# Residual GroupNorm blocks: three 3×3 convolutions and a per-channel GELU MLP

A Trainium2 kernel in raw Bass, and a series of changes to it. Each change is traced through the code, then its result is given.

The kernel runs twelve convolution steps, three layers over four images, with an eight-expert MLP between steps 7 and 8; each step has eight 512-column chunks, taken in four pairs. `scalar` and `gpsimd` normalise an image into high and low fp16 halves in `XN[g % 2]`, `sync` copies boundary rows into `HALO[g % 2]`, and `tensor` sums `centre`, `sides` and `halo` products in a ring of PSUM banks that `vector` adds back into `X`. The `halo` products run one pair behind the `sides` products, so a step's last `halo` pair is issued during the next step's first pair, or on its own after steps 7 and 11. During the MLP the bytes of `HALO` and `XN` hold weights and hidden activations. All order between engines, and between `gpsimd` instructions, comes from explicit semaphores.

## The inputs

The reference program's inputs, by name, type and shape:

~~~text
x: float32 [4, 8, 256, 256]
L0_conv_weight: float32 [8, 8, 3, 3]
L0_conv_bias: float32 [8]
L1_conv_weight: float32 [8, 8, 3, 3]
L1_conv_bias: float32 [8]
L2_conv_w1: float32 [8, 256, 1024]
L2_conv_b1: float32 [8, 1024]
L2_conv_w2: float32 [8, 1024, 256]
L2_conv_b2: float32 [8, 256]
L3_conv_weight: float32 [8, 8, 3, 3]
L3_conv_bias: float32 [8]
~~~

## The kernel

This version passes the check below.

~~~python
from contextlib import ExitStack
import concourse.bass as bass
from concourse import mybir
ALU = mybir.AluOpType
ACT = mybir.ActivationFunctionType
F32 = mybir.dt.float32
F16 = mybir.dt.float16
U32 = mybir.dt.uint32
ds = bass.ds
P = 128
NB, NC, NH, NW = 4, 8, 256, 256
R = 8
W2 = 2
HALF_P = NC * R
NT = NH // R
NJ = NW // W2
IMG = NT * NJ
CH = 512
NCH = IMG // CH
TC = CH // NJ
NPR = NCH // 2
PITCH = NJ + 2
GROUP = 2 * R * W2
EPS = 1e-5
NE, NF = 8, 1024
FT = NF // P
DH = W2
NPAIR = NB // 2
TT = 2 * NT
XS, WS, HS = 64.0, 256.0, 16.0
HK = 48
KH = HK + 1
SIDE, EDGE, CWN = P, P + HALF_P, P + 2 * HALF_P
RING = 5
G_RING = 4
G2_BANK, TR_BANK, STAT_BANK = 4, 6, 5
L3_BANKS = (1, 2, 3, 0, 4)
WARM_UP = 8
RSTD_STEPS = 3
HALO_HALF = 128
SPLIT = NCH // 2
PRODUCTS = ((0, 0), (1, 0), (0, 1))
def pieces(g):
    if g in (0, 8):
        return [(0, 1), (1, 1), (2, 2), (4, 2), (6, 2)]
    return [(i, 2) for i in range(0, NCH, 2)]
PIECES = [(g, i, n) for g in range(12) for i, n in pieces(g)]
PIECE_OF = {(g, i + k): m for m, (g, i, n) in enumerate(PIECES) for k in range(n)}
FIRST_PIECE = {g: PIECE_OF[g, 0] for g in range(12)}
ORDER = [("c", g, i) for g in range(8) for i in range(NCH)]
ORDER += [("y", b, i) for b in range(2) for i in range(NCH)]
for _g in range(8, 12):
    for _k in range(NPR):
        if _g < 10:
            ORDER += [("y", _g - 6, 2 * _k), ("y", _g - 6, 2 * _k + 1)]
        if (_g, _k) != (8, 0):
            _q = NCH * _g + 2 * _k - 2
            ORDER += [("c", _q // NCH, _q % NCH), ("c", _q // NCH, _q % NCH + 1)]
ORDER += [("c", 11, NCH - 2), ("c", 11, NCH - 1)]
X_NEW_AT = {k: n + 1 for n, k in enumerate(ORDER)}
PREPARED = {(g, k): (NCH * (g - 6) + 2 * k, NCH * (g - 6) + 2 * k + 1)
            for g in (6, 7) for k in range(NPR)}
def stat_of_step(g):
    return g if g < 8 else g + 4
def image_of_step(g):
    return g % 4
def bass_program(nc, x, consts, cw, w1, w2, out):
    ctx = ExitStack()
    def at(name, offset, shape, dt):
        return nc.alloc_sbuf_tensor_at(name, shape, dt, offset=offset)
    def sem(name):
        return nc.alloc_semaphore(name)
    base = (nc.sbuf_base + 31) // 32 * 32
    X_OFF = base
    XY_OFF = X_OFF + NB * IMG * 4
    XN_OFF = XY_OFF + NB * IMG * 4
    XN_SLOT = 2 * NT * PITCH * 2
    HALO_OFF = XN_OFF + 2 * XN_SLOT
    CW_OFF = HALO_OFF + 2 * XN_SLOT
    SCR_OFF = CW_OFF + 3 * 2 * CWN * 2
    C_OFF = SCR_OFF + 2 * 2 * CH * 4
    X = at("X", X_OFF, [P, NB * IMG], F32)
    XT = at("XT", XY_OFF, [P, NPAIR, TT, DH, NC, 2, R], F16)
    YT = at("YT", XY_OFF, [P, NPAIR, TT, DH, NC, R], F32)
    XN = [at(f"XN{s}", XN_OFF + s * XN_SLOT, [P, 2, NT, PITCH], F16) for s in range(2)]
    HALO = [at(f"HALO{s}", HALO_OFF + s * XN_SLOT, [P, 2, NT, PITCH], F16) for s in range(2)]
    HID = [at(f"HID{p}", XN_OFF + p * XN_SLOT, [P, 2, FT, CH], F16) for p in range(NPAIR)]
    W1F = at("W1F", HALO_OFF, [P, DH * NF], F32)
    W1S = at("W1S", HALO_OFF + DH * NF * 4, [P, 2, DH * NF], F16)
    W2F = at("W2F", HALO_OFF + XN_SLOT, [P, FT * NW], F32)
    W2S = at("W2S", HALO_OFF + XN_SLOT + FT * NW * 4, [P, 2, FT * NW], F16)
    PRE = at("PRE", XY_OFF + 3 * IMG * 4, [P, NCH, CH], F32)
    PRE3 = at("PRE3", XN_OFF + XN_SLOT, [P, NCH, CH], F32)
    CWF = at("CWF", XY_OFF, [P, 3, CWN], F32)
    CWT = at("CWT", CW_OFF, [P, 2, 3, CWN], F16)
    SCR = at("SCR", SCR_OFF, [P, 2, 2 * CH], F32)
    o = C_OFF
    CONST = at("CONST", o, [P, 2 * P + (FT + DH) * NE], F32); o += (2 * P + (FT + DH) * NE) * 4
    ST = at("ST", o, [P, 4, NCH, 6], F32); o += 4 * NCH * 6 * 4
    MV = at("MV", o, [P, 16, 2], F32); o += 16 * 2 * 4
    SM = at("SM", o, [P, 16, 5], F32); o += 16 * 5 * 4
    SC = at("SC", o, [P, 16, 2], F32); o += 16 * 2 * 4
    RS = at("RS", o, [P, 8], F32); o += 32
    assert o <= nc.sbuf_usable_end, (o, nc.sbuf_usable_end)
    IDF, GRP, BT = CONST[:, 0:P], CONST[:, P:2 * P], CONST[:, 2 * P:]
    HALF = RS[:, 2:3]
    PS = nc.alloc_psum_tensor("PS", [P, 8 * CH], F32)
    def bank(k, p0=0, p1=P):
        if isinstance(k, int):
            return PS[p0:p1, k * CH:(k + 1) * CH]
        return PS[p0:p1, ds(k * CH, CH)]
    def conv_bank(q):
        return q % RING if q < 8 * NCH else L3_BANKS[(q - 8 * NCH) % RING]
    def stat_psum(n, col):
        k = 0 if n == 12 else STAT_BANK
        return PS[:, k * CH + col:k * CH + col + 1]
    def pre(m):
        return PRE[:, m % NCH] if m < 3 * NCH else PRE3[:, m % NCH]
    def xt_part(m, part):
        b, j = m // NCH, m % NCH
        tt = (b % 2) * NT + j * TC
        return XT[:, b // 2, tt:tt + TC, :, :, part, :].rearrange("p t h c r -> p (t h c) r")
    def tr_bank(m):
        return bank(TR_BANK + m % 2).rearrange("p (k r) -> p k r", r=R)
    def yt_part(e, p, dh):
        if isinstance(e, int):
            return YT[:, p, :, dh, e, :]
        return YT[:, p, :, dh, ds(e, 1), :].rearrange("p t e r -> p t (e r)")
    def x_chunk(b, i, n=1):
        return X[:, b * IMG + i * CH:b * IMG + (i + n) * CH]
    x0_in = [sem(f"x0_in{k}") for k in range(4)]
    x1_in = [sem(f"x1_in{k}") for k in range(2)]
    x2_in, x3_in = sem("x2_in"), sem("x3_in")
    cst_in, cw_in = sem("cst_in"), sem("cw_in")
    ones_in = sem("ones_in")
    halo_a = [sem(f"halo_a{s}") for s in range(2)]
    halo_b = [sem(f"halo_b{s}") for s in range(2)]
    w1_in, w2_in = sem("w1_in"), sem("w2_in")
    out_done = sem("out_done")
    half_ok = sem("half_ok")
    pads_ok = [sem(f"pads_ok{s}") for s in range(2)]
    ones_ok = sem("ones_ok")
    zero_ok = [sem(f"zero_ok{s}") for s in range(2)]
    cw_hi, cw_ok = sem("cw_hi"), sem("cw_ok")
    bn_ok = sem("bn_ok")
    mv_ok = sem("mv_ok")
    mean_mm = sem("mean_mm")
    dev_ok = sem("dev_ok")
    spread_ok = sem("spread_ok")
    var_mm = sem("var_mm")
    var_ok = sem("var_ok")
    rstd_ok = sem("rstd_ok")
    norm_ok = sem("norm_ok")
    xn_ok = sem("xn_ok")
    hi_ok = sem("hi_ok")
    lo_ok = sem("lo_ok")
    side_mm = sem("side_mm")
    conv_mm = sem("conv_mm")
    x_new = sem("x_new")
    pre_ok = sem("pre_ok")
    pre_mm = sem("pre_mm")
    xt_hi = sem("xt_hi")
    xt_lo = sem("xt_lo")
    w1_hi, w1_ok = sem("w1_hi"), sem("w1_ok")
    w2_hi, w2_ok = sem("w2_hi"), sem("w2_ok")
    g1_mm = sem("g1_mm")
    gelu_ok = sem("gelu_ok")
    hid_hi, hid_ok = sem("hid_hi"), sem("hid_ok")
    g2_mm = sem("g2_mm")
    yt_ok = sem("yt_ok")
    ty_mm = sem("ty_mm")
    block = ctx.enter_context(nc.Block())
    @block.sync
    def _(sp):
        def load_image(b, t0, t1, signal):
            sp.dma_start(X[:, b * IMG + t0 * NJ:b * IMG + t1 * NJ], x[b][:, t0 * NJ:t1 * NJ]
                         ).then_inc(signal, 16)
        def store_image(b, t0, t1):
            sp.dma_start(out[b][:, t0 * NJ:t1 * NJ], X[:, b * IMG + t0 * NJ:b * IMG + t1 * NJ]
                         ).then_inc(out_done, 16)
        for k in range(4):
            load_image(0, k * NT // 4, (k + 1) * NT // 4, x0_in[k])
        for k in range(2):
            load_image(1, k * NT // 2, (k + 1) * NT // 2, x1_in[k])
        load_image(2, 0, NT, x2_in)
        def shifted_rows(s, rows, p0, p1, by, t0, nt, shift, signal):
            run = (nt - 1) * PITCH + NJ
            src = XN[s][p0:p1:R].rearrange("p k t j -> p k (t j)")
            dst = HALO[s][rows:rows + (p1 - p0 + R - 1) // R].rearrange("p k t j -> p k (t j)")
            f = (t0 + by) * PITCH + 1 + shift
            sp.dma_start(dst[:, :, t0 * PITCH:t0 * PITCH + run], src[:, :, f:f + run]
                         ).then_inc(signal, 16)
        def halo_part(s, t0, t1, signal):
            for below in range(2):
                row = 0 if below else R - 1
                u0, u1 = (t0, min(t1, NT - 1)) if below else (max(t0, 1), t1)
                by = 1 if below else -1
                for half in range(2):
                    to = half * HALF_P
                    shifted_rows(s, to + 16 * below, row, P, by, u0, u1 - u0, 0, signal)
                    w = 1 - half
                    shifted_rows(s, to + 32 + 8 * below, w * HALF_P + row, (w + 1) * HALF_P,
                                 by, u0, u1 - u0, -1 if w == 1 else 1, signal)
        def halos(g):
            s = g % 2
            if g >= 2:
                sp.wait_ge(conv_mm, 2 * NCH * (g - 1))
            sp.wait_ge(pads_ok[s], 1 if g < 8 else 2)
            sp.wait_ge(zero_ok[s], 2 if g < 8 else 4)
            sp.wait_ge(lo_ok, PIECE_OF[g, SPLIT] + 1)
            halo_part(s, 0, NT // 2, halo_a[s])
            sp.wait_ge(lo_ok, PIECE_OF[g, NCH - 1] + 1)
            halo_part(s, NT // 2, NT, halo_b[s])
        def copy_ones():
            for p0 in (HK, HALF_P + HK):
                sp.dma_start(HALO[1][p0:p0 + 1, 0], HALO[0][p0:p0 + 1, 0]).then_inc(ones_in, 16)
        def load_w1(e):
            if e > 0:
                sp.wait_ge(w1_ok, e)
            sp.dma_start(W1F[:], w1[e]).then_inc(w1_in, 16)
        def load_w2(e):
            if e > 0:
                sp.wait_ge(w2_ok, e)
            sp.dma_start(W2F[:], w2[e]).then_inc(w2_in, 16)
        for g in range(8):
            halos(g)
            if g == 0:
                load_image(3, 0, NT, x3_in)
                sp.wait_ge(ones_ok, 2)
                copy_ones()
        sp.wait_ge(conv_mm, 2 * NCH * 7)
        load_w1(0)
        sp.wait_ge(conv_mm, 2 * NCH * 8)
        load_w2(0)
        for e in range(1, NE):
            load_w1(e)
            load_w2(e)
        sp.wait_ge(ones_ok, 4)
        sp.wait_ge(g2_mm, 4 * NE)
        copy_ones()
        for g in range(8, 12):
            halos(g)
            if g >= 9:
                sp.wait_ge(x_new, X_NEW_AT["c", g - 1, NCH - 1])
                store_image(g - 9, 0, NT)
        for i in range(NCH):
            sp.wait_ge(x_new, X_NEW_AT["c", 11, i])
            store_image(NB - 1, TC * i, TC * (i + 1))
        sp.wait_ge(out_done, 16 * (NB - 1 + NCH))
    ONES_BITS = 0x54005400
    @block.gpsimd
    def _(pool):
        def set_ones(nth):
            for k, p0 in enumerate((32, HALF_P + 32)):
                rows = HALO[0][p0:p0 + KH - 32, 0].rearrange("p t j -> p (t j)")
                pool.memset(rows.bitcast(U32), ONES_BITS).then_inc(ones_ok, 1)
                pool.wait_ge(ones_ok, 2 * nth + k + 1)
        def zero_halo(s, nth):
            for k, p0 in enumerate((0, HALF_P)):
                pool.memset(HALO[s][p0:p0 + HK, :, 0:NT:NT - 1], 0.0).then_inc(zero_ok[s], 1)
                pool.wait_ge(zero_ok[s], 2 * nth + k + 1)
        def zero_pads(s, nth):
            pool.memset(XN[s][:, :, :, 0:PITCH:PITCH - 1], 0.0).then_inc(pads_ok[s], 1)
            pool.wait_ge(pads_ok[s], nth + 1)
        def scale_and_bias(n):
            pool.wait_ge(var_ok, 2 * (n + 1))
            r0, t = RS[:, 0:1], RS[:, 1:2]
            pool.tensor_tensor(r0, SM[:, n, 2:3], HALF, ALU.pow).then_inc(rstd_ok, 1)
            pool.wait_ge(rstd_ok, RSTD_STEPS * n + 1)
            pool.tensor_scalar(t, r0, r0, SM[:, n, 4:5], ALU.mult, ALU.mult).then_inc(rstd_ok, 1)
            pool.wait_ge(rstd_ok, RSTD_STEPS * n + 2)
            pool.tensor_scalar(SC[:, n, 0:1], t, 1.5 * XS, r0, ALU.add, ALU.mult
                               ).then_inc(rstd_ok, 1)
            pool.wait_ge(rstd_ok, RSTD_STEPS * n + 3)
            pool.tensor_tensor(SC[:, n, 1:2], SM[:, n, 3:4], SC[:, n, 0:1], ALU.mult
                               ).then_inc(norm_ok, 1)
        def low_part(m):
            g, i, n = PIECES[m]
            pool.wait_ge(xn_ok, m + 1)
            pool.wait_ge(hi_ok, m + 1)
            rows = slice(i * TC, (i + n) * TC)
            pool.tensor_tensor(XN[g % 2][:, 1, rows, 1:NJ + 1],
                               SCR[:, m % 2, 0:n * CH].rearrange("p (t j) -> p t j", j=NJ),
                               XN[g % 2][:, 0, rows, 1:NJ + 1], ALU.subtract).then_inc(lo_ok, 1)
        def low_parts(g):
            for k in range(len(pieces(g))):
                low_part(FIRST_PIECE[g] + k)
        def pre_chunk(m):
            b, j = m // NCH, m % NCH
            if m == 0:
                pool.wait_ge(cw_ok, 1)
            if NCH <= m < 3 * NCH:
                pool.wait_ge(pre_mm, m - NCH + 1)
            if m == 3 * NCH:
                pool.wait_ge(conv_mm, 2 * NCH * 8)
            pool.wait_ge(norm_ok, 8 + b + 1)
            pool.tensor_scalar(pre(m), x_chunk(b, j), SC[:, 8 + b, 0:1], SC[:, 8 + b, 1:2],
                               ALU.mult, ALU.add).then_inc(pre_ok, 1)
        pool.memset(HALF, -0.5).then_inc(half_ok, 1)
        pool.wait_ge(half_ok, 1)
        set_ones(0)
        for s in range(2):
            zero_halo(s, 0)
            zero_pads(s, 0)
        for n in range(4):
            scale_and_bias(n)
            low_parts(n)
        scale_and_bias(4)
        low_parts(4)
        scale_and_bias(5)
        scale_and_bias(6)
        low_parts(5)
        scale_and_bias(7)
        low_parts(6)
        scale_and_bias(8)
        for k in range(NPR):
            pre_chunk(2 * k)
            pre_chunk(2 * k + 1)
            low_part(FIRST_PIECE[7] + k)
        for b in range(1, NB):
            scale_and_bias(8 + b)
            for j in range(NCH):
                pre_chunk(NCH * b + j)
        pool.wait_ge(g1_mm, NE * NPAIR * FT)
        set_ones(1)
        zero_halo(0, 1)
        pool.wait_ge(g2_mm, 4 * (NE - 1) + 2)
        zero_pads(0, 1)
        scale_and_bias(12)
        low_part(FIRST_PIECE[8])
        low_part(FIRST_PIECE[8] + 1)
        pool.wait_ge(g2_mm, 4 * NE)
        zero_halo(1, 1)
        zero_pads(1, 1)
        for k in range(2, len(pieces(8))):
            low_part(FIRST_PIECE[8] + k)
        for g in range(9, 12):
            scale_and_bias(g + 4)
            low_parts(g)
    @block.scalar
    def _(act):
        act.dma_start(CWF[:].rearrange("p l k -> p (l k)"), cw).then_inc(cw_in, 16)
        act.dma_start(CONST[:], consts).then_inc(cst_in, 16)
        act.wait_ge(half_ok, 1)
        act.activation(RS[:, 3:4], HALF, ACT.Gelu)
        def normalise_piece(m):
            g, i, n = PIECES[m]
            s, b, k = g % 2, image_of_step(g), stat_of_step(g)
            src = x_chunk(b, i, n)
            act.activation(XN[s][:, 0, i * TC:(i + n) * TC, 1:NJ + 1],
                           src.rearrange("p (t j) -> p t j", j=NJ), ACT.Identity,
                           bias=SC[:, k, 1:2], scale=SC[:, k, 0:1]).then_inc(hi_ok, 1)
            if m >= 2:
                act.wait_ge(lo_ok, m - 1)
            act.activation(SCR[:, m % 2, 0:n * CH], src, ACT.Identity,
                           bias=SC[:, k, 1:2], scale=SC[:, k, 0:1]).then_inc(xn_ok, 1)
        def slot_free(g):
            act.wait_ge(norm_ok, stat_of_step(g) + 1)
            if g >= 2:
                act.wait_ge(side_mm, 2 * NPR * (g - 1))
                act.wait_ge(halo_a[g % 2], HALO_HALF * (g // 2))
                act.wait_ge(halo_b[g % 2], HALO_HALF * (g // 2))
            if g == 8:
                act.wait_ge(hid_ok, NE * NPAIR * FT)
            if g in (8, 9):
                act.wait_ge(g2_mm, 4 * (NE - 1) + 2 * (g - 7))
        def normalise(g):
            slot_free(g)
            for k in range(len(pieces(g))):
                normalise_piece(FIRST_PIECE[g] + k)
        def xt_high(m):
            act.wait_ge(pre_mm, m + 1)
            act.copy(xt_part(m, 0), tr_bank(m)).then_inc(xt_hi, 1)
        def split_high(src, dst, landed, made, e):
            act.wait_ge(landed, 16 * e + 16)
            act.activation(dst[:, 0], src[:], ACT.Copy, scale=WS).then_inc(made, 1)
        def gelu(e, ft, a):
            act.wait_ge(g1_mm, a + 1)
            act.activation(SCR[:, ft % 2, 0:CH], bank(ft % G_RING), ACT.Gelu,
                           bias=BT[:, ds(e * FT + ft, 1)], scale=1.0 / (XS * WS)
                           ).then_inc(gelu_ok, 1)
        def first_hidden():
            for ft in range(FT):
                if ft == 0:
                    act.wait_ge(lo_ok, FIRST_PIECE[8])
                elif ft >= 2:
                    act.wait_ge(hid_ok, ft - 1)
                gelu(0, ft, ft)
                xt_high(2 * NCH + ft)
                if ft == 3:
                    split_high(W2F, W2S, w2_in, w2_hi, 0)
        def last_hidden(e):
            for ft in range(FT):
                a = e * 16 + FT + ft
                act.wait_ge(hid_ok, a - 1)
                gelu(e, ft, a)
                act.wait_ge(gelu_ok, a + 1)
                act.activation(HID[1][:, 0, ft], SCR[:, ft % 2, 0:CH], ACT.Copy, scale=HS
                               ).then_inc(hid_hi, 1)
        def hidden(e, p):
            for ft in range(FT):
                act.wait_ge(hid_ok, e * 16 + p * FT + (ft - 1))
                gelu(e, ft, e * 16 + p * FT + ft)
        def next_w1(e):
            act.wait_ge(g1_mm, e * 16)
            split_high(W1F, W1S, w1_in, w1_hi, e)
        def result(e, p, dh):
            act.wait_ge(g2_mm, e * 4 + (p * DH + dh + 1))
            act.activation(
                yt_part(e, p, dh),
                bank(G2_BANK + dh).rearrange("p (t r) -> p t r", r=R),
                ACT.Identity, bias=BT[:, ds(e * DH + (NE * FT + dh), 1)],
                scale=1.0 / (HS * WS)).then_inc(yt_ok, 1)
        def results(e):
            for p in range(NPAIR):
                for dh in range(DH):
                    result(e, p, dh)
        act.wait_ge(cst_in, 16)
        for g in range(7):
            normalise(g)
        slot_free(7)
        for k in range(NPR):
            normalise_piece(FIRST_PIECE[7] + k)
            xt_high(2 * k)
            xt_high(2 * k + 1)
        for k in range(NPR):
            xt_high(NCH + 2 * k)
            xt_high(NCH + 2 * k + 1)
            if k == 2:
                split_high(W1F, W1S, w1_in, w1_hi, 0)
        first_hidden()
        for j in range(NCH):
            xt_high(3 * NCH + j)
            if j == NCH // 2:
                result(0, 0, 0)
        result(0, 0, 1)
        hidden(0, 1)
        next_w1(1)
        result(0, 1, 0)
        result(0, 1, 1)
        def expert(e):
            act.wait_ge(g2_mm, e * 4)
            split_high(W2F, W2S, w2_in, w2_hi, e)
            with act.Fori(0, NPAIR) as p:
                hidden(e, p)
        with act.Fori(1, NE - 1) as e:
            expert(e)
            next_w1(e + 1)
            results(e)
        e = NE - 1
        act.wait_ge(g2_mm, e * 4)
        split_high(W2F, W2S, w2_in, w2_hi, e)
        hidden(e, 0)
        result(e, 0, 0)
        result(e, 0, 1)
        last_hidden(e)
        slot_free(8)
        normalise_piece(FIRST_PIECE[8])
        result(e, 1, 0)
        normalise_piece(FIRST_PIECE[8] + 1)
        result(e, 1, 1)
        for k in range(2, len(pieces(8))):
            normalise_piece(FIRST_PIECE[8] + k)
        for g in range(9, 12):
            normalise(g)
    @block.vector
    def _(dve):
        bn_count = [0]
        def stats_chunk(n, src, slot):
            dve.bn_stats(ST[:, n % 4, slot], src).then_inc(bn_ok, 1)
            bn_count[0] += 1
        def aggregate(n):
            dve.wait_ge(bn_ok, bn_count[0])
            dve.bn_aggr(MV[:, n], ST[:, n % 4].rearrange("p c s -> p (c s)")
                        ).then_inc(mv_ok, 1)
        def deviation(n):
            dve.wait_ge(mean_mm, n + 1)
            mean = stat_psum(n, 0)
            dve.tensor_tensor(SM[:, n, 0:1], MV[:, n, 0:1], mean, ALU.subtract
                              ).then_inc(dev_ok, 1)
            dve.tensor_scalar(SM[:, n, 3:4], mean, -1.0, None, ALU.mult).then_inc(dev_ok, 1)
            dve.wait_ge(dev_ok, 2 * n + 2)
            dve.scalar_tensor_tensor(out=SM[:, n, 1:2], in0=SM[:, n, 0:1],
                                     scalar=SM[:, n, 0:1], in1=MV[:, n, 1:2],
                                     op0=ALU.mult, op1=ALU.add).then_inc(spread_ok, 1)
        def variance(n):
            dve.wait_ge(var_mm, n + 1)
            dve.tensor_scalar(SM[:, n, 2:3], stat_psum(n, 1), EPS, None, ALU.add
                              ).then_inc(var_ok, 1)
            dve.tensor_scalar(SM[:, n, 4:5], stat_psum(n, 1), EPS, -0.5 * XS, ALU.add, ALU.mult
                              ).then_inc(var_ok, 1)
        def input_stats(b, i):
            if b == 0:
                dve.wait_ge(x0_in[i // 2], 16)
            elif b == 1:
                dve.wait_ge(x1_in[i // 4], 16)
            else:
                dve.wait_ge(x2_in if b == 2 else x3_in, 16)
            stats_chunk(b, x_chunk(b, i), i)
        def conv_update(g, i):
            q, xc = NCH * g + i, x_chunk(image_of_step(g), i)
            dve.wait_ge(conv_mm, 2 * (q + 1))
            dve.scalar_tensor_tensor(out=xc, in0=bank(conv_bank(q)), scalar=1.0 / (XS * WS),
                                     in1=xc, op0=ALU.mult, op1=ALU.add).then_inc(x_new, 1)
        def conv_stats(g, i):
            dve.wait_ge(x_new, X_NEW_AT["c", g, i])
            stats_chunk(4 + g, x_chunk(image_of_step(g), i), i)
        def xt_low(m):
            dve.wait_ge(xt_hi, m + 1)
            dve.tensor_tensor(xt_part(m, 1), tr_bank(m), xt_part(m, 0), ALU.subtract
                              ).then_inc(xt_lo, 1)
        def mlp_chunk(b, i):
            m = NCH * b + i
            xc = x_chunk(b, i)
            dve.wait_ge(ty_mm, m + 1)
            dve.tensor_tensor(xc, bank(TR_BANK + m % 2), xc, ALU.add).then_inc(x_new, 1)
            dve.wait_ge(x_new, X_NEW_AT["y", b, i])
            stats_chunk(12 + b, xc, i)
        def split_low(src, dst, landed, high, made, e):
            dve.wait_ge(landed, 16 * e + 16)
            dve.wait_ge(high, e + 1)
            dve.scalar_tensor_tensor(out=dst[:, 1], in0=src[:], scalar=WS, in1=dst[:, 0],
                                     op0=ALU.mult, op1=ALU.subtract).then_inc(made, 1)
        dve.wait_ge(cw_in, 16)
        dve.tensor_scalar(CWT[:, 0], CWF[:], WS, None, ALU.mult).then_inc(cw_hi, 1)
        dve.wait_ge(cw_hi, 1)
        dve.scalar_tensor_tensor(out=CWT[:, 1].rearrange("p l k -> p (l k)"),
                                 in0=CWF[:].rearrange("p l k -> p (l k)"), scalar=WS,
                                 in1=CWT[:, 0].rearrange("p l k -> p (l k)"),
                                 op0=ALU.mult, op1=ALU.subtract).then_inc(cw_ok, 1)
        for i in range(NCH):
            input_stats(0, i)
        aggregate(0)
        deviation(0)
        variance(0)
        for i in range(NCH):
            input_stats(1, i)
        aggregate(1)
        deviation(1)
        for g in range(8):
            for i in range(NCH):
                conv_update(g, i)
                if g < 2 and i < NCH // 2:
                    input_stats(g + 2, 2 * i)
                    input_stats(g + 2, 2 * i + 1)
                elif g < 2:
                    conv_stats(0, i - NCH // 2 + g * NCH // 2)
                elif g == 2:
                    conv_stats(1, i)
                    conv_stats(2, i)
                else:
                    conv_stats(g, i)
                if i == 1 and g == 0:
                    variance(1)
                if i == 3 and g < 2:
                    aggregate(g + 2)
                    deviation(g + 2)
                if i == 5 and g < 2:
                    variance(g + 2)
                if i == 1 and g == 2:
                    deviation(4)
                if i == 3 and g == 2:
                    variance(4)
                if i == 1 and g == 3:
                    deviation(5)
                if i == 3 and g == 3:
                    variance(5)
                    deviation(6)
                if i == 5 and g == 3:
                    variance(6)
                if i == 1 and g >= 4:
                    deviation(3 + g)
                if i == 3 and g >= 4:
                    variance(3 + g)
                after = (g, (i + 1) // 2) if i < NCH - 1 else (g + 1, 0)
                if i % 2 and after in PREPARED:
                    for m in PREPARED[after]:
                        xt_low(m)
                if (g, i) == (7, 5):
                    split_low(W1F, W1S, w1_in, w1_hi, w1_ok, 0)
            if g == 1:
                aggregate(4)
            if g == 2:
                aggregate(5)
                aggregate(6)
            if g >= 3:
                aggregate(4 + g)
        def hidden(e, p, extra=None, first=False, high=True):
            if not first:
                dve.wait_ge(g2_mm, e * 4 + (2 * p - 2))
            for ft in range(FT):
                a = e * 16 + (p * FT + ft)
                if high:
                    dve.wait_ge(gelu_ok, a + 1)
                    dve.tensor_scalar(HID[p][:, 0, ft], SCR[:, ft % 2, 0:CH], HS, None, ALU.mult
                                      ).then_inc(hid_hi, 1)
                dve.wait_ge(hid_hi, a + 1)
                dve.scalar_tensor_tensor(out=HID[p][:, 1, ft], in0=SCR[:, ft % 2, 0:CH],
                                         scalar=HS, in1=HID[p][:, 0, ft], op0=ALU.mult,
                                         op1=ALU.subtract).then_inc(hid_ok, 1)
                if extra is not None:
                    extra(ft)
        def next_w1(e):
            split_low(W1F, W1S, w1_in, w1_hi, w1_ok, e)
        def w2_parts(e):
            split_low(W2F, W2S, w2_in, w2_hi, w2_ok, e)
        def in_first(ft):
            xt_low(2 * NCH + ft)
            if ft == 3:
                deviation(11)
            if ft == 5:
                variance(11)
                w2_parts(0)
        hidden(0, 0, in_first, first=True)
        for j in range(NCH):
            xt_low(3 * NCH + j)
        dve.wait_ge(pre_mm, NB * NCH)
        hidden(0, 1, first=True)
        next_w1(1)
        with dve.Fori(1, NE - 1) as e:
            w2_parts(e)
            for p in range(NPAIR):
                hidden(e, p)
            next_w1(e + 1)
        e = NE - 1
        w2_parts(e)
        hidden(e, 0)
        hidden(e, 1, lambda ft: mlp_chunk(0, ft), high=False)
        aggregate(12)
        deviation(12)
        mlp_chunk(1, 0)
        variance(12)
        for i in range(1, NCH):
            mlp_chunk(1, i)
        aggregate(13)
        for g in range(8, 12):
            for k in range(NPR):
                if g < 10:
                    mlp_chunk(g - 6, 2 * k)
                    if (g, k) == (8, 0):
                        deviation(13)
                    mlp_chunk(g - 6, 2 * k + 1)
                    if (g, k) == (8, 1):
                        variance(13)
                    if k == NPR - 1:
                        aggregate(g + 6)
                if (g, k) != (8, 0):
                    q = NCH * g + 2 * k - 2
                    conv_update(q // NCH, q % NCH)
                    conv_update(q // NCH, q % NCH + 1)
                if g < 10 and k == NPR - 1:
                    deviation(g + 6)
                if 8 < g < 11 and k == 0:
                    variance(g + 5)
        conv_update(11, NCH - 2)
        conv_update(11, NCH - 1)
    @block.tensor
    def _(pe):
        def group_mean(n):
            pe.wait_ge(mv_ok, n + 1)
            if n == 12:
                pe.wait_ge(gelu_ok, NE * NPAIR * FT)
            elif n == 13:
                pe.wait_ge(yt_ok, 4 * NE)
            elif n >= 1:
                pe.wait_ge(var_ok, 2 * n)
            pe.matmul(stat_psum(n, 0), GRP, MV[:, n, 0:1], start=True, stop=True
                      ).then_inc(mean_mm, 1)
        def group_variance(n):
            pe.wait_ge(spread_ok, n + 1)
            pe.matmul(stat_psum(n, 1), GRP, SM[:, n, 1:2], start=True, stop=True
                      ).then_inc(var_mm, 1)
        def centre(g, i):
            s, l, q = g % 2, g // 4, NCH * g + i
            if 8 * NCH <= q < 8 * NCH + RING:
                pe.wait_ge(gelu_ok, NE * NPAIR * FT)
                if i == 3:
                    pe.wait_ge(var_ok, 2 * 13)
                if i == 4:
                    pe.wait_ge(yt_ok, 4 * NE)
            elif q >= RING:
                pe.wait_ge(x_new, X_NEW_AT["c", (q - RING) // NCH, (q - RING) % NCH])
            to, rows = bank(conv_bank(q)), slice(i * TC, (i + 1) * TC)
            for n, (part, w) in enumerate(((0, 0), (0, 1), (1, 0))):
                if n == 0:
                    pe.wait_ge(hi_ok, PIECE_OF[g, i] + 1)
                if n == 2:
                    pe.wait_ge(lo_ok, PIECE_OF[g, i] + 1)
                pe.matmul(to, CWT[:, w, l, 0:P], XN[s][:, part, rows, 1:NJ + 1],
                          start=(n == 0), stop=False)
        def sides(g, i, part, w, last):
            s, l, k = g % 2, g // 4, conv_bank(NCH * g + i)
            rows = slice(i * TC, (i + 1) * TC)
            odd = pe.matmul(bank(k, HALF_P, P), CWT[0:HALF_P, w, l, SIDE:EDGE],
                            XN[s][0:HALF_P, part, rows, 2:NJ + 2], start=False, stop=False)
            even = pe.matmul(bank(k, 0, HALF_P), CWT[HALF_P:P, w, l, SIDE:EDGE],
                             XN[s][HALF_P:P, part, rows, 0:NJ], start=False, stop=False)
            if last:
                even.then_inc(side_mm, 1)
                odd.then_inc(side_mm, 1)
        def halo(g, i, part, w, last):
            s, l, k = g % 2, g // 4, conv_bank(NCH * g + i)
            rows, kh = slice(i * TC, (i + 1) * TC), KH if part == 0 else HK
            even = pe.matmul(bank(k, 0, HALF_P), CWT[0:kh, w, l, EDGE:CWN],
                             HALO[s][0:kh, part, rows, 0:NJ], start=False, stop=last)
            odd = pe.matmul(bank(k, HALF_P, P), CWT[HALF_P:HALF_P + kh, w, l, EDGE:CWN],
                            HALO[s][HALF_P:HALF_P + kh, part, rows, 0:NJ],
                            start=False, stop=last)
            if last:
                even.then_inc(conv_mm, 1)
                odd.then_inc(conv_mm, 1)
        def tiles(pair, behind):
            for c in range(2):
                if behind is not None and c == 0:
                    g, k = behind
                    arrived = halo_a if 2 * k < SPLIT else halo_b
                    pe.wait_ge(arrived[g % 2], HALO_HALF * (g // 2 + 1))
                    pe.wait_ge(side_mm, 2 * (NPR * g + k + 1))
                for n, (part, w) in enumerate(PRODUCTS):
                    if pair is not None:
                        g, k = pair
                        sides(g, 2 * k + c, part, w, n == 2 and c == 1)
                    if behind is not None:
                        g, k = behind
                        halo(g, 2 * k + c, part, w, n == 2)
        def before_step(g):
            if g == 0:
                pe.wait_ge(cw_ok, 1)
            pe.wait_ge(pads_ok[g % 2], 1 if g < 8 else 2)
            pe.wait_ge(zero_ok[g % 2], 2 if g < 8 else 4)
            if g == 0:
                pe.wait_ge(ones_ok, 2)
            if g == 8:
                pe.wait_ge(ones_ok, 4)
            if g in (1, 9):
                pe.wait_ge(ones_in, 32 if g == 1 else 64)
        def pre_transposes(m):
            pe.wait_ge(pre_ok, m + 1)
            if m >= 2:
                pe.wait_ge(xt_lo, m - 1)
            to = bank(TR_BANK + m % 2)
            for t in range(TC):
                mm = pe.transpose(to[:, t * P:(t + 1) * P],
                                  pre(m)[:, t * NJ:(t + 1) * NJ], IDF)
            mm.then_inc(pre_mm, 1)
        def result_transposes(b, i):
            m = NCH * b + i
            if m < 2:
                pe.wait_ge(xt_lo, NB * NCH)
                pe.wait_ge(yt_ok, 4 * (NE - 1) + 2)
            else:
                pe.wait_ge(x_new, X_NEW_AT["y", (m - 2) // NCH, (m - 2) % NCH])
            if b >= 2:
                pe.wait_ge(yt_ok, 4 * NE)
            to = bank(TR_BANK + m % 2)
            for t in range(TC):
                tt = (b % 2) * NT + i * TC + t
                mm = pe.transpose(to[:, t * NJ:(t + 1) * NJ],
                                  YT[:, b // 2, tt].rearrange("p h c r -> p (h c r)"), IDF)
            mm.then_inc(ty_mm, 1)
        def hidden(e, p, between=None):
            for ft in range(FT):
                a = e * 16 + (p * FT + ft)
                if isinstance(e, int) and a < G_RING:
                    pe.wait_ge(x_new, X_NEW_AT["c", 7, NCH - G_RING + a])
                else:
                    pe.wait_ge(gelu_ok, a - (G_RING - 1))
                if ft == 0:
                    pe.wait_ge(w1_ok, e + 1)
                    if isinstance(e, int) and e == 0:
                        pe.wait_ge(xt_lo, 2 * NCH * (p + 1))
                n = 0
                for h in range(DH):
                    for part, w in ((0, 0), (1, 0), (0, 1)):
                        if isinstance(e, int):
                            rhs = XT[:, p, :, h, e, part, :]
                        else:
                            rhs = XT[:, p, :, h, ds(e, 1), part, :].rearrange(
                                "p t e r -> p t (e r)")
                        mm = pe.matmul(
                            bank(ft % G_RING),
                            W1S[:, w, h * NF + ft * P:h * NF + (ft + 1) * P],
                            rhs, start=(n == 0), stop=(n == 3 * DH - 1))
                        n += 1
                mm.then_inc(g1_mm, 1)
                if between is not None:
                    between(ft)
        def output(e, p, h, between=None):
            k = p * DH + h
            if isinstance(e, int) and 4 * e + k < 2:
                pe.wait_ge(var_ok, 2 * 12)
            else:
                pe.wait_ge(yt_ok, e * 4 + (k - 1))
            for ft in range(FT):
                if h == 0:
                    pe.wait_ge(hid_ok, e * 16 + (p * FT + ft + 1))
                if ft == 0 and k == 0:
                    pe.wait_ge(w2_ok, e + 1)
                for part, w in ((0, 0), (1, 0), (0, 1)):
                    mm = pe.matmul(bank(G2_BANK + h),
                                   W2S[:, w, ft * NW + h * P:ft * NW + (h + 1) * P],
                                   HID[p][:, part, ft],
                                   start=(ft == 0 and part == 0 and w == 0),
                                   stop=(ft == FT - 1 and w == 1))
                if between is not None:
                    if ft == FT - 1:
                        mm.then_inc(g2_mm, 1)
                    between(ft)
            if between is None:
                mm.then_inc(g2_mm, 1)
        def expert(e):
            for p in range(NPAIR):
                hidden(e, p)
            for p in range(NPAIR):
                for h in range(DH):
                    output(e, p, h)
        pe.wait_ge(cst_in, 16)
        group_mean(0)
        group_variance(0)
        for _ in range(WARM_UP):
            pe.matmul(PS[:, 0:P], GRP, IDF, start=True, stop=True)
        for g in range(8):
            before_step(g)
            for k in range(NPR):
                centre(g, 2 * k)
                centre(g, 2 * k + 1)
                if (g, k) == (0, 1):
                    group_mean(1)
                if g in (1, 2) and k == 0:
                    group_variance(g + 1)
                q = NPR * g + k - 1
                tiles((g, k), (q // NPR, q % NPR) if q >= 0 else None)
                if (g, k) == (0, 1):
                    group_variance(1)
                if g < 2 and k == NPR - 1:
                    group_mean(g + 2)
                if g == 2 and k == 1:
                    group_mean(4)
                if g == 2 and k == 2:
                    group_variance(4)
                if g == 3 and k == 1:
                    group_mean(5)
                if g == 3 and k == 2:
                    group_variance(5)
                    group_mean(6)
                if g == 3 and k == 3:
                    group_variance(6)
                if g >= 4 and k == 1:
                    group_mean(3 + g)
                if g >= 4 and k == 2:
                    group_variance(3 + g)
                if (g, k) in PREPARED:
                    for m in PREPARED[g, k]:
                        pre_transposes(m)
        tiles(None, (7, NPR - 1))
        def in_first_hidden(ft):
            pre_transposes(2 * NCH + ft)
            if ft == 3:
                group_mean(11)
            if ft == 5:
                group_variance(11)
        def in_first_output(ft):
            steps = [2, 4, 5, 7, 9, 10, 12, 13]
            if h * FT + ft in steps:
                pre_transposes(3 * NCH + steps.index(h * FT + ft))
        hidden(0, 0, in_first_hidden)
        for h in range(DH):
            output(0, 0, h, in_first_output)
        hidden(0, 1)
        for h in range(DH):
            output(0, 1, h)
        with pe.Fori(1, NE - 1) as e:
            expert(e)
        e = NE - 1
        hidden(e, 0)
        for h in range(DH):
            output(e, 0, h)
        def in_output_0(ft):
            if ft == 5:
                group_mean(12)
                result_transposes(1, 0)
            if ft == 7:
                group_variance(12)
                result_transposes(1, 1)
        def in_output_1(ft):
            if ft < 7 and ft != 3:
                result_transposes(1, 2 + (ft if ft < 3 else ft - 1))
        hidden(e, 1, lambda ft: result_transposes(0, ft))
        output(e, 1, 0, in_output_0)
        output(e, 1, 1, in_output_1)
        for g in range(8, 12):
            before_step(g)
            for k in range(NPR):
                centre(g, 2 * k)
                centre(g, 2 * k + 1)
                if (g, k) == (8, 0):
                    group_mean(13)
                if (g, k) == (8, 1):
                    group_variance(13)
                if g < 10:
                    result_transposes(g - 6, 2 * k)
                    result_transposes(g - 6, 2 * k + 1)
                q = NPR * (g - 8) + k - 1
                tiles((g, k), (8 + q // NPR, q % NPR) if q >= 0 else None)
                if g < 10 and k == NPR - 1:
                    group_mean(g + 6)
                if 8 < g < 11 and k == 0:
                    group_variance(g + 5)
        tiles(None, (11, NPR - 1))
    ctx.close()
CONVS = ("L0", "L1", "L3")
def conv_bands(np, weights, biases):
    bands = np.zeros((3, P, CWN), np.float32)
    for l in range(3):
        taps = weights[l].transpose(1, 2, 3, 0)
        centre = np.zeros((W2, NC, R, W2, NC, R), np.float32)
        side = np.zeros((W2, NC, R, NC, R), np.float32)
        for ro in range(R):
            for ri in range(max(0, ro - 1), min(R, ro + 2)):
                for wo in range(W2):
                    for wi in range(W2):
                        centre[wi, :, ri, wo, :, ro] = taps[:, ri - ro + 1, wi - wo + 1]
                side[0, :, ri, :, ro] = taps[:, ri - ro + 1, 2]
                side[1, :, ri, :, ro] = taps[:, ri - ro + 1, 0]
        edge = np.zeros((W2, HALF_P, NC, R), np.float32)
        for wo in range(W2):
            for below in range(2):
                ro, ky = (R - 1, 2) if below else (0, 0)
                for wi in range(W2):
                    r0 = 16 * below + NC * wi
                    edge[wo, r0:r0 + NC, :, ro] = taps[:, ky, wi - wo + 1]
                r0 = 32 + 8 * below
                edge[wo, r0:r0 + NC, :, ro] = taps[:, ky, 2 * wo]
            edge[wo, HK] = biases[l][:, None]
        bands[l, :, 0:P] = centre.reshape(P, P)
        bands[l, :, SIDE:EDGE] = side.reshape(P, HALF_P)
        bands[l, :, EDGE:CWN] = edge.reshape(P, HALF_P)
    return bands.transpose(1, 0, 2).reshape(P, 3 * CWN)
def kernel(**inputs):
    import concourse.bacc as bacc
    import numpy as np
    from concourse.bass_utils import run_bass_kernel_spmd
    nc = bacc.Bacc("TRN2", target_bir_lowering=False, num_devices=1)
    given = {name: np.asarray(a) for name, a in inputs.items()}
    arrays = {}
    tiled = given["x"].reshape(NB, NC, NT, R, NJ, W2)
    arrays["x"] = tiled.transpose(0, 5, 1, 3, 2, 4).reshape(NB, P, IMG)
    same = np.arange(P) % HALF_P // (2 * R)
    group = np.where(same[:, None] == same[None, :], np.float32(1.0 / GROUP), np.float32(0.0))
    b1 = given["L2_conv_b1"].reshape(NE * FT, P).transpose(1, 0)
    b2 = given["L2_conv_b2"].reshape(NE, NJ, DH).transpose(1, 0, 2).reshape(P, NE * DH)
    arrays["consts"] = np.concatenate([np.eye(P, dtype=np.float32), group, b1, b2], 1)
    arrays["conv_bands"] = conv_bands(np, [given[f"{l}_conv_weight"] for l in CONVS],
                                      [given[f"{l}_conv_bias"] for l in CONVS])
    arrays["w1"] = given["L2_conv_w1"].reshape(NE, P, DH * NF)
    w2 = given["L2_conv_w2"].reshape(NE, FT, P, NJ, DH)
    arrays["w2"] = w2.transpose(0, 2, 1, 4, 3).reshape(NE, P, FT * NW)
    arrays = {name: np.ascontiguousarray(a) for name, a in arrays.items()}
    t = {name: nc.dram_tensor(name, a.shape, F32, kind="ExternalInput").ap()
         for name, a in arrays.items()}
    out = nc.dram_tensor("out", (NB, P, IMG), F32, kind="ExternalOutput").ap()
    bass_program(nc, t["x"], t["consts"], t["conv_bands"], t["w1"], t["w2"], out)
    y = np.asarray(run_bass_kernel_spmd(nc, [arrays], core_ids=[0]).results[0]["out"])
    y = y.reshape(NB, W2, NC, R, NT, NJ).transpose(0, 2, 4, 3, 5, 1)
    return np.ascontiguousarray(y.reshape(NB, NC, NH, NW))
~~~

## The check

Each version is built for the chip and then run in the instruction-level simulator with its race detector on. The run must end, and the outputs must be finite and agree with the reference within bounds. A version can fail by a data race (a PSUM bank conflict among them), a semaphore race, a deadlock, NaN or inf, wrong values, a read of memory that it has not written, or a refusal by the build. The simulator fills memory that was never written with NaN and refuses most reads of bytes that still belong to an earlier tile.

## Change 1, to the kernel above

~~~diff
--- before.py
+++ after.py
@@ -228,9 +228,9 @@
                 load_image(3, 0, NT, x3_in)
                 sp.wait_ge(ones_ok, 2)
                 copy_ones()
-        sp.wait_ge(conv_mm, 2 * NCH * 7)
+        sp.wait_ge(conv_mm, NCH * 7)
         load_w1(0)
-        sp.wait_ge(conv_mm, 2 * NCH * 8)
+        sp.wait_ge(conv_mm, NCH * 8)
         load_w2(0)
         for e in range(1, NE):
             load_w1(e)
~~~

The two waits on `conv_mm` that `sync` makes before `load_w1(0)` and `load_w2(0)` are lowered from `2 * NCH * 7` and `2 * NCH * 8` to `NCH * 7` and `NCH * 8`. Two things are to be checked: whether the DMA into `W1F` starts only after step 6's last `halo` read of `HALO[0]`, and whether the DMA into `W2F` starts only after step 7's last `halo` read of `HALO[1]`.

`halo` adds two to `conv_mm` per chunk, so a step of eight chunks adds 16. The counts 56 and 64 stand for the middle and the end of step 3. `sync` has already passed `halos(7)`, whose `sp.wait_ge(conv_mm, 2 * NCH * (g - 1))` asks for 96, so both new waits are met on arrival and order nothing.

What still precedes `load_w1(0)` is the `lo_ok` wait for step 7's last piece. `scalar` normalises that piece after `xt_high` of chunk 5, which needs `pre_mm` at 6; `tensor` issues that transpose at pair (6, 2), behind the `halo` matmuls of step 6's chunks 0 to 3 only. `W1F` covers the first 8,192 bytes of `HALO[0]`. Chunk 4 reads rows 16 to 19 there, from byte 4,160, in the `tiles` call of pair (6, 3), and no wait puts the DMA behind it: a data race.

`load_w2(0)` has the same hole. Count 64 says nothing about step 7, which still reads `HALO[1]`. `sync` issues the `W1F` load first, so that race is met first.

Verdict: it fails with a data race.

Result: the version failed with a data race.

~~~text
RaceCondition: Single-core race (core 0)
WRITE(W1F_58) without proper synchronization with prior op READ(HALO0_54) which is PE instruction #867, but this WRITE is only synchronized with PE instructions through #850. The current op is SDMA packets on HWDGE queue of SP (qSPDynamicHW) engines 0,1,2,3,4,5,6,7,8,9,10,11,12,13,14,15 (#138 on engine 0).
Prior Instruction I-3514 :  PE Matmult out=[dt.float32@PS_set+1024:[[4096, 64], [1, 512]]] in=[dt.float16@HALO0_54_set+2080:[[8320, 49], [130, 4], [1, 128]], dt.float16@CWT_65_set+1216:[[1536, 49], [1, 64]]] start_tensor_calc=False stop_tensor_calc=True tile_size=(64, 64) tile_position=(0, 0)  update:S[conv_mm]++1
[cut]
~~~

## Change 2, to the kernel above

~~~diff
--- before.py
+++ after.py
@@ -357,7 +357,7 @@
         def slot_free(g):
             act.wait_ge(norm_ok, stat_of_step(g) + 1)
             if g >= 2:
-                act.wait_ge(side_mm, 2 * NPR * (g - 1))
+                act.wait_ge(side_mm, NPR * (g - 1))
                 act.wait_ge(halo_a[g % 2], HALO_HALF * (g // 2))
                 act.wait_ge(halo_b[g % 2], HALO_HALF * (g // 2))
             if g == 8:
~~~

In `slot_free` the count of `side_mm` that `scalar` waits for is lowered from `2 * NPR * (g - 1)` to `NPR * (g - 1)`. Two things are to be checked: whether `normalise_piece` writes `XN[g % 2]` only after the last `sides` matmul of step `g - 2` has read it, and whether `low_part`, ordered behind `hi_ok` and `xn_ok`, writes the low half only after those reads too.

`sides` adds two to `side_mm` per pair, eight per step. For steps 2 and 3 the `norm_ok` wait closes the gap: it needs `group_variance(2)` and `group_variance(3)`, which `tensor` issues after the first two `centre` calls of steps 1 and 2, behind every `sides` matmul of steps 0 and 1.

At step 4 the wait asks for 12 where the end of step 2 is 24. `norm_ok` at 5 needs `group_variance(4)`, issued at `g == 2 and k == 2` after that pair's `tiles`; `side_mm` then stands at 22. Chunks 0 to 5 of step 2 have been read, but `centre(2, 6)` and all of pair 3 come later on the queue. `halo_a` and `halo_b` count DMAs, not these matmuls. So `normalise_piece` writes rows 24 to 31 of the high half of `XN[0]` with no order behind `centre(2, 6)`, which reads rows 24 to 27: a data race.

`low_part` waits only for `xn_ok` and `hi_ok`, so its write of the same rows in the low half has no order behind pair 3 either. It follows the high write through `hi_ok`, so the high write races first.

Verdict: it fails with a data race.

Result: the version failed with a data race.

~~~text
RaceCondition: Single-core race (core 0)
WRITE(XN0_52) without proper synchronization with prior op READ(XN0_52) which is PE instruction #338, but this WRITE is only synchronized with PE instructions through #336.
Prior Instruction I-2818 :  PE Matmult out=[dt.float32@PS_set+1024:[[4096, 128], [1, 512]]] in=[dt.float16@XN0_52_set+3121:[[8320, 128], [130, 4], [1, 128]], dt.float16@CWT_65_set+768:[[1536, 128], [1, 128]]] start_tensor_calc=False stop_tensor_calc=False tile_size=(128, 128) tile_position=(0, 0) 
Current Instruction I-874 : ACT Activation out=[dt.float16@XN0_52_set+3121:[[8320, 128], [130, 8], [1, 128]]] in=[dt.float32@X_49_set+3072:[[16384, 128], [1, 1024]], dt.float32@SC_71_set+9:[[32, 128], [1, 1]], dt.float32@SC_71_set+8:[[32, 128], [1, 1]], 0] func=ActivationFunctionType.Identity  update:S[hi_ok]++1
~~~

## Change 3, to the kernel above

~~~diff
--- before.py
+++ after.py
@@ -499,7 +499,7 @@
             stats_chunk(b, x_chunk(b, i), i)
         def conv_update(g, i):
             q, xc = NCH * g + i, x_chunk(image_of_step(g), i)
-            dve.wait_ge(conv_mm, 2 * (q + 1))
+            dve.wait_ge(conv_mm, q + 1)
             dve.scalar_tensor_tensor(out=xc, in0=bank(conv_bank(q)), scalar=1.0 / (XS * WS),
                                      in1=xc, op0=ALU.mult, op1=ALU.add).then_inc(x_new, 1)
         def conv_stats(g, i):
~~~

The wait on `conv_mm` in `conv_update` is lowered from `2 * (q + 1)` to `q + 1`, while `halo` still increments `conv_mm` twice per chunk. Two things are to be checked: whether `conv_update` reads `bank(conv_bank(q))` only after both last `halo` matmuls of chunk `q`, and whether the `x_new` increment that follows lets `centre` restart that bank only when its sum is complete.

For each product of a chunk, `halo` issues a matmul into partitions 0 to 63 of the bank and then one into partitions 64 to 127, and each adds one to `conv_mm` on the last product. For chunk 0 the wait is now 1. The first matmul's increment alone meets it, while the second matmul may still be writing partitions 64 to 127 of bank 0.

`vector` then reads `bank(conv_bank(q))` on all 128 partitions. Its earlier wait in `deviation(1)` reaches only `group_mean(1)`, which `tensor` issues before these `halo` matmuls. The Trainium skill (PSUM — Partial Sum Buffer) makes a TensorE write and a VectorE read in one bank and quadrant at once a collision, which the hardware does not arbitrate. That is an unordered access, and the sum read can lack a product.

For chunk 1 the wait is 2, which chunk 0 alone supplies. `centre` restarts a bank behind that bank's `halo` matmuls on one queue, and matmuls complete in program order, so the accumulation itself has ended by then. But `x_new` no longer shows that `vector` took the finished sum. The collision at chunk 0 is met first.

Verdict: it fails with a data race.

Result: the version failed with a data race.

~~~text
PsumBankConflict: PSUM bank conflict (core 0): DVE READ(PS) and the earlier PE WRITE(PS) both use PSUM bank 0, partitions 64-95, and nothing orders them: the earlier instruction is PE instruction #47 and engine DVE is only synchronized with PE instructions through #46. Two engines may not access one 2048-byte PSUM bank within the same 32-partition quadrant at the same time, reads included and whether or not their bytes overlap (here partitions 64-127 on PE and 0-127 on DVE): the bank is one single-ported RAM per partition and the hardware does not arbitrate. On trn2 the NEFF runs to completion and NRT reports TRAINIUM_NC_ERROR_TYPE_PSUM_COLLISION (NRT_EXEC_COMPLETED_WITH_ERR, code 1004), a colliding read can return corrupted data and a colliding Activation or DVE write is mostly dropped; measured for every pairing of a PE write, an Activation read or write and a DVE read or write in one block, clean across quadrants and across banks. Order the two with a semaphore wait, or put them on different banks. (neuron-cc's scheduler fences such pairs, in a pass concourse does not run; Tile serializes the accesses to each PSUM bank.)
[cut]
~~~

## Change 4, to the kernel above

~~~diff
--- before.py
+++ after.py
@@ -204,7 +204,7 @@
         def halos(g):
             s = g % 2
             if g >= 2:
-                sp.wait_ge(conv_mm, 2 * NCH * (g - 1))
+                sp.wait_ge(conv_mm, NCH * (g - 1))
             sp.wait_ge(pads_ok[s], 1 if g < 8 else 2)
             sp.wait_ge(zero_ok[s], 2 if g < 8 else 4)
             sp.wait_ge(lo_ok, PIECE_OF[g, SPLIT] + 1)
@@ -228,9 +228,9 @@
                 load_image(3, 0, NT, x3_in)
                 sp.wait_ge(ones_ok, 2)
                 copy_ones()
-        sp.wait_ge(conv_mm, 2 * NCH * 7)
+        sp.wait_ge(conv_mm, NCH * 7)
         load_w1(0)
-        sp.wait_ge(conv_mm, 2 * NCH * 8)
+        sp.wait_ge(conv_mm, NCH * 8)
         load_w2(0)
         for e in range(1, NE):
             load_w1(e)
@@ -250,18 +250,15 @@
     ONES_BITS = 0x54005400
     @block.gpsimd
     def _(pool):
-        def set_ones(nth):
-            for k, p0 in enumerate((32, HALF_P + 32)):
+        def set_ones():
+            for p0 in (32, HALF_P + 32):
                 rows = HALO[0][p0:p0 + KH - 32, 0].rearrange("p t j -> p (t j)")
                 pool.memset(rows.bitcast(U32), ONES_BITS).then_inc(ones_ok, 1)
-                pool.wait_ge(ones_ok, 2 * nth + k + 1)
-        def zero_halo(s, nth):
-            for k, p0 in enumerate((0, HALF_P)):
+        def zero_halo(s):
+            for p0 in (0, HALF_P):
                 pool.memset(HALO[s][p0:p0 + HK, :, 0:NT:NT - 1], 0.0).then_inc(zero_ok[s], 1)
-                pool.wait_ge(zero_ok[s], 2 * nth + k + 1)
-        def zero_pads(s, nth):
+        def zero_pads(s):
             pool.memset(XN[s][:, :, :, 0:PITCH:PITCH - 1], 0.0).then_inc(pads_ok[s], 1)
-            pool.wait_ge(pads_ok[s], nth + 1)
         def scale_and_bias(n):
             pool.wait_ge(var_ok, 2 * (n + 1))
             r0, t = RS[:, 0:1], RS[:, 1:2]
@@ -292,16 +289,17 @@
             if NCH <= m < 3 * NCH:
                 pool.wait_ge(pre_mm, m - NCH + 1)
             if m == 3 * NCH:
-                pool.wait_ge(conv_mm, 2 * NCH * 8)
+                pool.wait_ge(conv_mm, NCH * 8)
             pool.wait_ge(norm_ok, 8 + b + 1)
             pool.tensor_scalar(pre(m), x_chunk(b, j), SC[:, 8 + b, 0:1], SC[:, 8 + b, 1:2],
                                ALU.mult, ALU.add).then_inc(pre_ok, 1)
         pool.memset(HALF, -0.5).then_inc(half_ok, 1)
+        set_ones()
+        pool.wait_ge(ones_ok, 2)
+        for s in range(2):
+            zero_halo(s)
+            zero_pads(s)
         pool.wait_ge(half_ok, 1)
-        set_ones(0)
-        for s in range(2):
-            zero_halo(s, 0)
-            zero_pads(s, 0)
         for n in range(4):
             scale_and_bias(n)
             low_parts(n)
@@ -322,16 +320,17 @@
             for j in range(NCH):
                 pre_chunk(NCH * b + j)
         pool.wait_ge(g1_mm, NE * NPAIR * FT)
-        set_ones(1)
-        zero_halo(0, 1)
+        set_ones()
+        pool.wait_ge(ones_ok, 4)
+        zero_halo(0)
         pool.wait_ge(g2_mm, 4 * (NE - 1) + 2)
-        zero_pads(0, 1)
+        zero_pads(0)
         scale_and_bias(12)
         low_part(FIRST_PIECE[8])
         low_part(FIRST_PIECE[8] + 1)
         pool.wait_ge(g2_mm, 4 * NE)
-        zero_halo(1, 1)
-        zero_pads(1, 1)
+        zero_halo(1)
+        zero_pads(1)
         for k in range(2, len(pieces(8))):
             low_part(FIRST_PIECE[8] + k)
         for g in range(9, 12):
@@ -357,7 +356,7 @@
         def slot_free(g):
             act.wait_ge(norm_ok, stat_of_step(g) + 1)
             if g >= 2:
-                act.wait_ge(side_mm, 2 * NPR * (g - 1))
+                act.wait_ge(side_mm, NPR * (g - 1))
                 act.wait_ge(halo_a[g % 2], HALO_HALF * (g // 2))
                 act.wait_ge(halo_b[g % 2], HALO_HALF * (g // 2))
             if g == 8:
@@ -499,7 +498,7 @@
             stats_chunk(b, x_chunk(b, i), i)
         def conv_update(g, i):
             q, xc = NCH * g + i, x_chunk(image_of_step(g), i)
-            dve.wait_ge(conv_mm, 2 * (q + 1))
+            dve.wait_ge(conv_mm, q + 1)
             dve.scalar_tensor_tensor(out=xc, in0=bank(conv_bank(q)), scalar=1.0 / (XS * WS),
                                      in1=xc, op0=ALU.mult, op1=ALU.add).then_inc(x_new, 1)
         def conv_stats(g, i):
@@ -691,31 +690,28 @@
         def sides(g, i, part, w, last):
             s, l, k = g % 2, g // 4, conv_bank(NCH * g + i)
             rows = slice(i * TC, (i + 1) * TC)
-            odd = pe.matmul(bank(k, HALF_P, P), CWT[0:HALF_P, w, l, SIDE:EDGE],
-                            XN[s][0:HALF_P, part, rows, 2:NJ + 2], start=False, stop=False)
-            even = pe.matmul(bank(k, 0, HALF_P), CWT[HALF_P:P, w, l, SIDE:EDGE],
-                             XN[s][HALF_P:P, part, rows, 0:NJ], start=False, stop=False)
+            pe.matmul(bank(k, HALF_P, P), CWT[0:HALF_P, w, l, SIDE:EDGE],
+                      XN[s][0:HALF_P, part, rows, 2:NJ + 2], start=False, stop=False)
+            mm = pe.matmul(bank(k, 0, HALF_P), CWT[HALF_P:P, w, l, SIDE:EDGE],
+                           XN[s][HALF_P:P, part, rows, 0:NJ], start=False, stop=False)
             if last:
-                even.then_inc(side_mm, 1)
-                odd.then_inc(side_mm, 1)
+                mm.then_inc(side_mm, 1)
         def halo(g, i, part, w, last):
             s, l, k = g % 2, g // 4, conv_bank(NCH * g + i)
             rows, kh = slice(i * TC, (i + 1) * TC), KH if part == 0 else HK
-            even = pe.matmul(bank(k, 0, HALF_P), CWT[0:kh, w, l, EDGE:CWN],
-                             HALO[s][0:kh, part, rows, 0:NJ], start=False, stop=last)
-            odd = pe.matmul(bank(k, HALF_P, P), CWT[HALF_P:HALF_P + kh, w, l, EDGE:CWN],
-                            HALO[s][HALF_P:HALF_P + kh, part, rows, 0:NJ],
-                            start=False, stop=last)
+            pe.matmul(bank(k, 0, HALF_P), CWT[0:kh, w, l, EDGE:CWN],
+                      HALO[s][0:kh, part, rows, 0:NJ], start=False, stop=last)
+            mm = pe.matmul(bank(k, HALF_P, P), CWT[HALF_P:HALF_P + kh, w, l, EDGE:CWN],
+                           HALO[s][HALF_P:HALF_P + kh, part, rows, 0:NJ],
+                           start=False, stop=last)
             if last:
-                even.then_inc(conv_mm, 1)
-                odd.then_inc(conv_mm, 1)
+                mm.then_inc(conv_mm, 1)
         def tiles(pair, behind):
             for c in range(2):
                 if behind is not None and c == 0:
                     g, k = behind
                     arrived = halo_a if 2 * k < SPLIT else halo_b
                     pe.wait_ge(arrived[g % 2], HALO_HALF * (g // 2 + 1))
-                    pe.wait_ge(side_mm, 2 * (NPR * g + k + 1))
                 for n, (part, w) in enumerate(PRODUCTS):
                     if pair is not None:
                         g, k = pair
~~~

`sides` and `halo` now increment once per matmul pair, the `side_mm` and `conv_mm` waits are halved to match, `tiles` loses its `side_mm` wait, and several `gpsimd` waits between memsets are dropped or moved. Two things are to be checked: whether each remaining increment implies that both matmuls of its pair have completed, and whether `halo` matmuls stay ordered after the `sides` matmuls into the same bank.

`sides` and `halo` now increment on the second matmul of a pair. Matmuls start and complete in program order, so the first has completed too. One `side_mm` per pair and one `conv_mm` per chunk agree with the halved waits.

Without the `side_mm` wait, `tiles` holds `halo` only for its DMAs. A `sides` matmul with weights at partitions 64 to 127 and a `halo` matmul with weights from partition 0 write partitions 0 to 63 of one bank from different row tiles, with no wait that orders them. Any fault there would come later, because `before_step(0)` first waits for `ones_ok` at 2.

Before that, `gpsimd` issues `pool.memset(HALF, -0.5)` on 128 partitions and then `set_ones()`, with the `half_ok` wait moved behind the memsets. The Trainium skill (GPSIMD Engine Reference) says each Q7 core takes 16 partitions of an instruction and starts the next without waiting for the others. Counted from each instruction's first partition, partitions 32 to 47 fall to core 2 in the first memset and to core 0 in the second, which starts at partition 32. Two cores can write those partitions at once, though in different tensors: a data race.

Verdict: it fails with a data race.

Result: the version failed with a data race.

~~~text
RaceCondition: Serialization hazard (Pool instruction with Q7 core 2 writing SBUF partitions 32-47 then Pool instruction with Q7 core 0 writing SBUF partitions 32-47): the earlier instruction is Pool instruction #5 and engine Pool is only synchronized with Pool instructions through #4 when the current instruction issues; two Q7 cores both reading, or both writing, the same 16 SBUF partitions at the same time can corrupt data and hang the Pool engine (seen on trn2 hardware). Make the Pool engine wait for the earlier instruction's completion before it issues the current one.
Earlier instruction:
I-398 :  PL Memset out=[dt.float32@RS_72_set+2:[[8, 128], [1, 1]]] mode=Const constant=3204448256  update:S[half_ok]++1
Current instruction:
[cut]
~~~

## Change 5, to the kernel above

This one passes the check and is taken as given; a later change starts from it.

~~~diff
--- before.py
+++ after.py
@@ -691,10 +691,10 @@
         def sides(g, i, part, w, last):
             s, l, k = g % 2, g // 4, conv_bank(NCH * g + i)
             rows = slice(i * TC, (i + 1) * TC)
-            odd = pe.matmul(bank(k, HALF_P, P), CWT[0:HALF_P, w, l, SIDE:EDGE],
-                            XN[s][0:HALF_P, part, rows, 2:NJ + 2], start=False, stop=False)
-            even = pe.matmul(bank(k, 0, HALF_P), CWT[HALF_P:P, w, l, SIDE:EDGE],
-                             XN[s][HALF_P:P, part, rows, 0:NJ], start=False, stop=False)
+            even = pe.matmul(bank(k, HALF_P, P), CWT[0:HALF_P, w, l, SIDE:EDGE],
+                             XN[s][0:HALF_P, part, rows, 2:NJ + 2], start=False, stop=False)
+            odd = pe.matmul(bank(k, 0, HALF_P), CWT[HALF_P:P, w, l, SIDE:EDGE],
+                            XN[s][HALF_P:P, part, rows, 0:NJ], start=False, stop=False)
             if last:
                 even.then_inc(side_mm, 1)
                 odd.then_inc(side_mm, 1)
~~~

## Change 6, on top of change 5

~~~diff
--- before.py
+++ after.py
@@ -204,7 +204,7 @@
         def halos(g):
             s = g % 2
             if g >= 2:
-                sp.wait_ge(conv_mm, 2 * NCH * (g - 1))
+                sp.wait_ge(conv_mm, NCH * (g - 1))
             sp.wait_ge(pads_ok[s], 1 if g < 8 else 2)
             sp.wait_ge(zero_ok[s], 2 if g < 8 else 4)
             sp.wait_ge(lo_ok, PIECE_OF[g, SPLIT] + 1)
@@ -228,9 +228,9 @@
                 load_image(3, 0, NT, x3_in)
                 sp.wait_ge(ones_ok, 2)
                 copy_ones()
-        sp.wait_ge(conv_mm, 2 * NCH * 7)
+        sp.wait_ge(conv_mm, NCH * 7)
         load_w1(0)
-        sp.wait_ge(conv_mm, 2 * NCH * 8)
+        sp.wait_ge(conv_mm, NCH * 8)
         load_w2(0)
         for e in range(1, NE):
             load_w1(e)
@@ -292,7 +292,7 @@
             if NCH <= m < 3 * NCH:
                 pool.wait_ge(pre_mm, m - NCH + 1)
             if m == 3 * NCH:
-                pool.wait_ge(conv_mm, 2 * NCH * 8)
+                pool.wait_ge(conv_mm, NCH * 8)
             pool.wait_ge(norm_ok, 8 + b + 1)
             pool.tensor_scalar(pre(m), x_chunk(b, j), SC[:, 8 + b, 0:1], SC[:, 8 + b, 1:2],
                                ALU.mult, ALU.add).then_inc(pre_ok, 1)
@@ -499,7 +499,7 @@
             stats_chunk(b, x_chunk(b, i), i)
         def conv_update(g, i):
             q, xc = NCH * g + i, x_chunk(image_of_step(g), i)
-            dve.wait_ge(conv_mm, 2 * (q + 1))
+            dve.wait_ge(conv_mm, q + 1)
             dve.scalar_tensor_tensor(out=xc, in0=bank(conv_bank(q)), scalar=1.0 / (XS * WS),
                                      in1=xc, op0=ALU.mult, op1=ALU.add).then_inc(x_new, 1)
         def conv_stats(g, i):
@@ -701,14 +701,13 @@
         def halo(g, i, part, w, last):
             s, l, k = g % 2, g // 4, conv_bank(NCH * g + i)
             rows, kh = slice(i * TC, (i + 1) * TC), KH if part == 0 else HK
-            even = pe.matmul(bank(k, 0, HALF_P), CWT[0:kh, w, l, EDGE:CWN],
-                             HALO[s][0:kh, part, rows, 0:NJ], start=False, stop=last)
-            odd = pe.matmul(bank(k, HALF_P, P), CWT[HALF_P:HALF_P + kh, w, l, EDGE:CWN],
-                            HALO[s][HALF_P:HALF_P + kh, part, rows, 0:NJ],
-                            start=False, stop=last)
+            pe.matmul(bank(k, 0, HALF_P), CWT[0:kh, w, l, EDGE:CWN],
+                      HALO[s][0:kh, part, rows, 0:NJ], start=False, stop=last)
+            mm = pe.matmul(bank(k, HALF_P, P), CWT[HALF_P:HALF_P + kh, w, l, EDGE:CWN],
+                           HALO[s][HALF_P:HALF_P + kh, part, rows, 0:NJ],
+                           start=False, stop=last)
             if last:
-                even.then_inc(conv_mm, 1)
-                odd.then_inc(conv_mm, 1)
+                mm.then_inc(conv_mm, 1)
         def tiles(pair, behind):
             for c in range(2):
                 if behind is not None and c == 0:
~~~

`halo` now increments `conv_mm` once, on the second matmul of the last pair, and the waits on `conv_mm` are halved. Two things are to be checked: whether the second matmul's increment implies that the first, on the other half of the partitions, has also completed, and whether every wait on `conv_mm` in `sync`, `gpsimd` and `vector` names the same chunk as before.

In `halo` the first matmul writes partitions 0 to 63 of the bank and the second partitions 64 to 127, one after the other on the `tensor` queue. The increment sits on the second matmul of the last product. The Trainium skill (TensorE: Matmul & The Clock Gate) states that matmuls start and end in program order even when tiles overlap, and that one increment on the last is therefore sound. `tiles` issues chunks in rising `q`, so a count of `q + 1` means that both halves of chunks 0 to `q` are written and their `HALO` rows read.

Five waits read `conv_mm`. In `halos` 16(g - 1) becomes 8(g - 1), still the last chunk of step g - 2. Before the loads 112 and 128 become 56 and 64, the ends of steps 6 and 7. In `pre_chunk` 128 becomes 64, the end of step 7, before `PRE3` takes the bytes of `XN[1]`. In `conv_update` 2(q + 1) becomes q + 1, chunk `q`. `side_mm` keeps both increments per pair and its doubled waits in `slot_free` and `tiles`. Every wait releases at the same pair of matmuls.

Verdict: it passes the check.

Result: the version passed the check.

## Change 7, to the kernel above

~~~diff
--- before.py
+++ after.py
@@ -204,7 +204,7 @@
         def halos(g):
             s = g % 2
             if g >= 2:
-                sp.wait_ge(conv_mm, 2 * NCH * (g - 1))
+                sp.wait_ge(conv_mm, NCH * (g - 1))
             sp.wait_ge(pads_ok[s], 1 if g < 8 else 2)
             sp.wait_ge(zero_ok[s], 2 if g < 8 else 4)
             sp.wait_ge(lo_ok, PIECE_OF[g, SPLIT] + 1)
~~~

In `halos` the count of `conv_mm` that `sync` waits for is lowered from `2 * NCH * (g - 1)` to `NCH * (g - 1)`. Two things are to be checked: whether the DMAs on `halo_a[s]` write `HALO[s]` only after step `g - 2`'s `halo` matmuls have read those rows, and whether those on `halo_b[s]` follow that step's last pair, which `tiles` issues one pair behind.

The DMAs on `halo_a[s]` write rows 0 to 15 of `HALO[s]`, which chunks 0 to 3 of step g - 2 read. They wait for `lo_ok`, which follows `xn_ok` and so `slot_free(g)` with `side_mm` at `2 * NPR * (g - 1)`. The last `sides` matmul of step g - 2 lies in the `tiles` call of that step's pair 3, behind the `halo` matmuls of pairs 0 and 1, and matmuls complete in program order. Rows 0 to 15 are free.

The DMAs on `halo_b[s]` write rows 16 to 31, read by chunks 4 to 7. Chunks 6 and 7 form pair 3, whose `halo` matmuls `tensor` issues, for step 0, in step 1's first `tiles` call. At step 2 the wait asks for 8, and two increments per chunk make that chunks 0 to 3 of step 0.

The other path is `lo_ok` at 13. It needs `norm_ok` and so `group_variance(2)`, which `tensor` issues in step 1 just before the `tiles` call that holds pair 3 of step 0. So nothing puts the DMA into rows 16 to 31 of `HALO[0]` behind chunk 6's read of rows 24 to 27: a data race.

Verdict: it fails with a data race.

Result: the version failed with a data race.

~~~text
RaceCondition: Single-core race (core 0)
WRITE(HALO0_54) without proper synchronization with prior op READ(HALO0_54) which is PE instruction #139, but this WRITE is only synchronized with PE instructions through #128. The current op is SDMA packets on HWDGE queue of SP (qSPDynamicHW) engines 0,1,2,3,4,5,6,7,8,9,10,11,12,13,14,15 (#50 on engine 0).
Prior Instruction I-2561 :  PE Matmult out=[dt.float32@PS_set+512:[[4096, 64], [1, 512]]] in=[dt.float16@HALO0_54_set+3120:[[8320, 49], [130, 4], [1, 128]], dt.float16@CWT_65_set+960:[[1536, 49], [1, 64]]] start_tensor_calc=False stop_tensor_calc=True tile_size=(64, 64) tile_position=(0, 0)  update:S[conv_mm]++1
[cut]
~~~
